# Cross-attention with residual, then a routed mixture-of-experts feed-forward layer

A Trainium2 kernel in raw Bass, and a series of changes to it. Each change is traced through the code, then its result is given.

Each engine runs its own program and every order between engines is an explicit semaphore count. The attention part is a software pipeline of 21 steps over 16 sequences, in which step `n` works on up to five sequences at lags 0, 1, 3, 4 and 5; PE writes scores into three two-bank `pairs`, while the small results that ACT and DVE read go to `act_bank` and `dve_bank`. ACT and DVE wait at the head of a step for PE's results in their bank before they read it, and PE waits for those reads before it writes the bank in the next step. DVE then picks an expert for each token, PE counts each token's rank, Pool scatters the rows into `rows_dram`, and SP loads them back as 23 tiles of 128 rows through a ring of `R` = 6 buffers. Five of these tiles are started from an early table, before the last group of sequences is routed, and the other 18 follow from a late table.

## The inputs

The reference program's inputs, by name, type and shape:

~~~text
x: float32 [16, 128, 128]
ctx_1024: float32 [16, 128, 128]
g_xattn: float32 [1]
g_ffn: float32 [1]
L0_xattn_Wq: float32 [128, 128]
L0_xattn_bq: float32 [128]
L0_xattn_Wk: float32 [128, 128]
L0_xattn_bk: float32 [128]
L0_xattn_Wv: float32 [128, 128]
L0_xattn_bv: float32 [128]
L0_xattn_Wo: float32 [128, 128]
L0_xattn_bo: float32 [128]
L0_ffn_gate_w: float32 [128, 8]
L0_ffn_gate_b: float32 [8]
L0_ffn_w1: float32 [8, 128, 512]
L0_ffn_b1: float32 [8, 512]
L0_ffn_w2: float32 [8, 512, 128]
L0_ffn_b2: float32 [8, 128]
~~~

## The kernel

This version passes the check below. Parts that the changes do not touch are left out, as marked.

~~~python
import numpy as np
import concourse.bass as bass
from concourse import mybir
from contextlib import ExitStack
SEQS, QLEN, D = 16, 128, 128
HEADS, HD = 16, 8
EXPERTS, HID = 8, 512
TOKENS = SEQS * QLEN
P = 128
CHUNK = 4
CT = CHUNK * QLEN
CHUNKS = SEQS // CHUNK
PAIRS = HEADS // 2
TERMS = 6
SLOTS = 8
HALVES = 2
ROWS = 64
RING = 2
NPART = 3
VW = HD + 1
VZ = 2 * VW
HC = HID // P
CAP = TOKENS + P
TILES = TOKENS // P + EXPERTS - 1
XW = D + EXPERTS
RW = 144
SCALE_AT, SHIFT_AT, TOKEN_AT = XW, XW + 1, XW + 2
WROW = HID + HC * D + HC
WARM = 10
EPS = 1e-5
GROUP = CHUNK
GROUPS = SEQS // GROUP
EARLY = -(-((SEQS - GROUP) * QLEN - EXPERTS * (P - 1)) // P)
LATE = TILES - EARLY
FIRST_PACK = (("wk", D), ("bk", 1), ("wq", D), ("bq", 1), ("ident", P), ("bv", 1))
VALUE_PACK = (("wv", D),)
LATE_PACK = (("wo", D), ("wog", EXPERTS), ("gate_w", EXPERTS), ("centre", P), ("wo_rows", D), ("bo_col", 1),
             ("expert_no", EXPERTS), ("region", EXPERTS), ("upto", EXPERTS * EXPERTS), ("tiles_no", TILES),
             ("token_no", SEQS), ("spare", RW))
HALF_PACK = (("identb", P), ("before", P))
ROW_PACK = (("bo", D), ("bog", EXPERTS), ("gate_b", EXPERTS), ("gates", 2))
TERM_PARTS = {"q": (0, 1, 2, 0, 1, 0), "k": (0, 0, 0, 1, 1, 2)}
def build(nc, io):
    fp32, bf16 = mybir.dt.float32, mybir.dt.bfloat16
    i32, u32 = mybir.dt.int32, mybir.dt.uint32
    ALU, ACT, AX = mybir.AluOpType, mybir.ActivationFunctionType, mybir.AxisListType
    ds = bass.ds
    rows_dram = nc.dram_tensor("rows_dram", [EXPERTS * CAP + P, RW], fp32, kind="Internal").ap()
    with ExitStack() as ctx:
        def sb(name, shape, dt=fp32):
            return ctx.enter_context(nc.sbuf_tensor(name, shape, dt))
        def sem(name):
            return ctx.enter_context(nc.semaphore(name))
# ... lines 54 to 56 left out
        def field(pack, fields, name, width=None):
            at = 0
            for n, w in fields:
                if n == name:
                    return packs[pack][:, at:at + (width or w)]
                at += w
# ... lines 63 to 119 left out
        R = 6
# ... lines 121 to 123 left out
        def take(n, place_):
            used[place_] += n
            assert used[place_] <= spaces[place_].shape[-1]
            return spaces[place_][:, used[place_] - n:used[place_]]
# ... lines 128 to 134 left out
        pairs = [ctx.enter_context(nc.psum_tensor(f"pair{i}", [P, 2 * CT], fp32)) for i in range(3)]
        act_bank, dve_bank = (ctx.enter_context(nc.psum_tensor(f"bank{i}", [P, CT], fp32)) for i in (6, 7))
# ... lines 137 to 159 left out
        s_v, s_vc = sem("v_projected"), sem("v_ready")
        s_gwp, s_gwc, s_gox, s_wog = (sem(n) for n in ("gate_centred", "gwc_ready", "gate_products_ready", "wog_ready"))
        s_xgp, s_xg, s_xb = sem("x_gate_products_ready"), sem("x_gate_ready"), sem("x_plus_bias_ready")
        s_pool, s_chain = sem("pool_own_order"), sem("dve_own_order")
        s_s1, s_mx, s_nm, s_mt, s_mtc = (sem(n) for n in (
            "score_halves_ready", "maxima_halves_taken", "max_split", "max_transposed", "max_copied"))
        s_mrow = [sem(f"max_rows_stored_{u}") for u in range(4)]
        s_s2, s_exp, s_pv, s_ot, s_ott = (sem(n) for n in (
            "shifted_halves_ready", "probs_halves_ready", "pv_done", "pv_evacuated", "pv_transposed"))
        s_rs, s_norm, s_ht, s_htc, s_wo, s_x1 = (sem(n) for n in (
            "sums_inverted", "heads_normalised", "heads_transposed", "headsT_ready", "output_projected", "x1_ready"))
        s_st2, s_ag2, s_veps2, s_rstd2 = (sem(n) for n in ("x1_stats_ready", "x1_moments_ready", "x1_veps_ready", "x1_rstd_ready"))
        s_shift, s_gexp, s_oh, s_before, s_rank, s_routed = (sem(n) for n in (
            "gate_logits_shifted", "gate_exp_ready", "choice_ready", "earlier_choices_summed", "ranks_ready",
            "row_places_ready"))
        s_scat, s_scat_last = sem("first_rows_scattered"), sem("last_rows_scattered")
        s_taba, s_tabb, s_padrow, s_pad = (sem(n) for n in ("early_table_ready", "late_table_ready", "pad_rows_ready", "pads_stored"))
        s_tile = [sem(f"tile_loaded_{u}") for u in range(R)]
        s_out = [sem(f"result_stored_{u}") for u in range(R)]
        s_wexp, s_b2g, s_w1 = sem("expert_weights_loaded"), sem("b2_gated"), sem("w1_in_place")
        s_z, s_tt, s_ttc, s_up, s_ra, s_rv, s_down, s_xb2, s_res = (sem(n) for n in (
            "rows_scaled", "rows_transposed", "rowsT_ready", "hidden_ready", "relu_by_act", "relu_by_dve",
            "expert_out_ready", "rows_with_b2_ready", "result_ready"))
        class Order:
            def __init__(self, eng, s):
                self.eng, self.sem, self.n = eng, s, 0
            def after(self, ins):
                self.n += 1
                ins.then_inc(self.sem, 1)
                self.eng.wait_ge(self.sem, self.n)
        def wait(eng, s, value):
            if value > 0:
                eng.wait_ge(s, value)
        def chunk(c):
            return slice(c * CHUNK, (c + 1) * CHUNK)
        def tok(u):
            return slice(u * QLEN, (u + 1) * QLEN)
        def seq_of(n):
            return n // CHUNK, tok(n % CHUNK)
        ALL_STACK = 16 * TERMS
        LAG_MT, LAG_S2, LAG_PV, LAG_HT = 1, 3, 4, 5
        STEPS = SEQS + LAG_HT
        FRONT_K, FRONT_Q, FRONT_G = {1: 2, 4: 3}, {2: 2, 5: 3}, {3: 2, 6: 3}
        MOMENTS = {9: 0, 13: 1, 17: 2}
        CHOOSE, WEIGH, PLACE = {10: 0, 14: 1, 18: 2}, {10: 0, 14: 1, 18: 2}, {11: 0, 15: 1, 19: 2}
        def items(n):
            return [n - lag if 0 <= n - lag < SEQS else None for lag in (0, LAG_MT, LAG_S2, LAG_PV, LAG_HT)]
        def pair_uses():
            for n in range(STEPS):
                q, _, s, _, _ = items(n)
                for t in range(HALVES):
                    if s is not None:
                        yield "shifted", s, t
                    if q is not None:
                        yield "score", q, t
                if n in FRONT_K:
                    yield "k", FRONT_K[n], 0
                if n in FRONT_Q:
                    yield "q", FRONT_Q[n], 0
# ... lines 219 to 221 left out
        def front_bank(n, c):
            if c < 2:
                return bank[{"k": (0, 3), "q": (2, 5)}[n][c]]
            return bank[2 * home[n, c, 0]]
        def turned_bank(c):
            return bank[(1, 4)[c]] if c < 2 else bank[2 * home["k", c, 0] + 1]
        def value_bank(c):
            return bank[(6, 7)[c]] if c < 2 else bank[2 * home["q", c, 0] + 1]
        def group(g):
            return slice(g * GROUP, (g + 1) * GROUP)
        def pad(eng, e):
            first = eng.value_load(pad_rows[0:1, e:e + 1], min_val=0, max_val=EXPERTS * CAP)
            eng.dma_start(rows_dram[ds(first, P), :], spare).then_inc(s_pad, 16)
        def out_place(t):
            if t < EARLY - 1:
                return bank[6][:, t * D:(t + 1) * D]
            return bank[5 + (t - EARLY + 1) % 2][:, 0:D]
        PADS_SP = 5
        block = ctx.enter_context(nc.Block())
        @block.sync
        def _(sp):
            def load_x(c):
                sp.dma_start(x[:, chunk(c), 0:D], io["x"][:, chunk(c), :]).then_inc(s_xin[c], 16)
            def load_ctx(c):
                sp.dma_start(ctxT[:, c * CT:(c + 1) * CT], io["ctxT"][:, c * CT:(c + 1) * CT]).then_inc(s_cin[c], 16)
            def slots(c):
                zeros = io["zeros"].to_broadcast([2 * HD, PAIRS * CT])
                for n, slot, source in (("k", 6, io["minus"]), ("k", 7, zeros), ("q", 6, zeros), ("q", 7, zeros)):
                    sp.dma_start(stack[n][slot:P:SLOTS, c].rearrange("r g t -> r (g t)"), source).then_inc(s_slots[c], 16)
            def fill(n, c, k):
                if k == 0:
                    sp.wait_ge(s_high[n], c + 1)
                elif k == 1 and c == 0:
                    sp.wait_ge(s_mid[n], 1)
                else:
                    sp.wait_ge(s_low[n], c + 1)
                for s in range(TERMS):
                    if TERM_PARTS[n][s] == k:
                        sp.dma_start(stack[n][s:P:SLOTS, c], part[n][c % RING][:, k, :]).then_inc(s_stack[n][c], 16)
            def fill_lower(n, c):
                fill(n, c, 1)
                fill(n, c, 2)
# ... lines 264 to 266 left out
            for c in range(2, CHUNKS):
                load_x(c)
                load_ctx(c)
            sp.wait_ge(s_clear["k"], 1)
            sp.dma_start(kst[6:P:32, 0].rearrange("r g t -> r (g t)"), io["minus"][0:2 * HD:4, :]).then_inc(s_slots[0], 16)
            fill("k", 0, 0)
            slots(1)
            fill_lower("k", 0)
            sp.wait_ge(s_clear["q"], 1)
            fill("q", 0, 0)
            fill_lower("q", 0)
# ... lines 278 to 284 left out
            for m in range(SEQS):
                c, u = seq_of(m)
                sp.wait_ge(s_mtc, m + 1)
                sp.dma_start(qst[6:P:32, c, :, u], nmaxT[m % 2][:, :]).then_inc(s_mrow[m % 4], 16)
                if m in later:
                    later[m]()
                if m == 11:
                    sp.dma_start(b2g[:, :, :].rearrange("p e d -> p (e d)"), io["b2"].to_broadcast([P, EXPERTS * D])).then_inc(s_b2, 16)
                    sp.wait_ge(s_late, 16)
                    sp.dma_start(rows_dram[EXPERTS * CAP:EXPERTS * CAP + P, :], spare).then_inc(s_spare, 16)
                if m >= SEQS - EXPERTS:
                    e = m - (SEQS - EXPERTS)
                    sp.dma_start(wexp[:, e, :], io["wexp"][e * P:(e + 1) * P, :]).then_inc(s_wexp, 16)
            def load_tile(t):
                first = sp.value_load(tab[0:1, TILES + t:TILES + t + 1], min_val=0, max_val=EXPERTS * CAP)
                wait(sp, s_out[t % R], 16 * (t // R))
                sp.dma_start(rows[t % R], rows_dram[ds(first, P), :]).then_inc(s_tile[t % R], 16)
            sp.wait_ge(s_taba, 1)
            sp.wait_ge(s_scat, 16 * (SEQS - GROUP))
            for t in range(EARLY):
                load_tile(t)
            sp.wait_ge(s_padrow, 1)
            for e in range(PADS_SP):
                pad(sp, e)
            sp.wait_ge(s_tabb, 1)
            sp.wait_ge(s_spare, 16)
            sp.wait_ge(s_pad, 16 * EXPERTS)
            sp.wait_ge(s_scat_last, 16 * GROUP)
            for t in range(EARLY, TILES):
                load_tile(t)
            for u in range(R):
                sp.wait_ge(s_out[u], 16 * len(range(u, TILES, R)))
        @block.gpsimd
        def _(pool):
            order = Order(pool, s_pool)
            G = nc.gpsimd
            order.after(G.memset(power[:, :], -0.5))
            G.memset(kst[:, 0].rearrange("p g t -> p (g t)").bitcast(fp32), 0.0).then_inc(s_clear["k"], 1)
            G.memset(vall[:, :, :, VW:VZ + VW], 0.0)
            G.memset(vall[:, :, :, VZ + VW + HD:2 * VZ], 1.0)
            G.memset(vall[:, :, :, HD:VW], 1.0).then_inc(s_vzero, 1)
            def powers(c):
                pool.wait_ge(s_veps, c + 1)
                order.after(G.tensor_tensor(rstd[:, chunk(c)], veps[:, chunk(c)], power[:, chunk(c)], ALU.pow))
                order.after(G.tensor_tensor(shift[:, chunk(c)], mv[:, chunk(c), 0], rstd[:, chunk(c)], ALU.mult))
                order.after(G.tensor_scalar(shift[:, chunk(c)], shift[:, chunk(c)], -1.0, 0.0, ALU.mult, ALU.add))
                G.tensor_tensor(std[:, chunk(c)], veps[:, chunk(c)], rstd[:, chunk(c)], ALU.mult).then_inc(s_shift1, 1)
            def normalise(c):
                wait(pool, s_xt, c - RING + 1)
                for b in range(CHUNK):
                    at = c * CHUNK + b
                    ins = G.tensor_scalar(xn[c % RING][:, b, :], x[:, at, 0:D], rstd[:, at:at + 1], shift[:, at:at + 1],
                                          ALU.mult, ALU.add)
                ins.then_inc(s_xn["pool"], 1)
# ... lines 339 to 345 left out
            def add_bias(c):
                if c == 0:
                    pool.wait_ge(s_gates, 1)
                    pool.wait_ge(s_wog, 1)
                    order.after(G.tensor_tensor(box, box, gates[:, 0:1].to_broadcast([P, XW]), ALU.mult))
                pool.wait_ge(s_xg, c + 1)
                G.tensor_tensor(x[:, chunk(c), :], x[:, chunk(c), :], box.unsqueeze(1).to_broadcast([P, CHUNK, XW]), ALU.add)\
                 .then_inc(s_xb, 1)
            def powers2(g):
                pool.wait_ge(s_veps2, g + 1)
                G.tensor_tensor(rstd2[:, group(g)], veps2[:, group(g)], power[:, group(g)], ALU.pow).then_inc(s_rstd2, 1)
            def sum_earlier(g):
                pool.wait_ge(s_oh, g)
                ones_of = chosenb[g - 1]
                order.after(G.tensor_tensor(earlier[g][:, :], ones_of[:, 0, :], ones_of[:, 1, :], ALU.add))
                order.after(G.tensor_tensor(earlier[g][:, :], earlier[g][:, :], ones_of[:, 2, :], ALU.add))
                if g > 1:
                    order.after(G.tensor_tensor(earlier[g][:, :], earlier[g][:, :], earlier[g - 1][:, :], ALU.add))
                G.tensor_tensor(earlier[g][:, :], earlier[g][:, :], ones_of[:, 3, :], ALU.add).then_inc(s_before, 1)
            def scatter(seqs):
                for t in seqs:
                    pool.wait_ge(s_routed, t // GROUP + 1)
                    pool.indirect_dma_start(rows_dram, bass.IndirectOffsetOnAxis(ap=rowpos[:, t:t + 1], axis=0),
                                            routed[:, t, :], None).then_inc(s_scat if t < SEQS - GROUP else s_scat_last, 16)
            powers(0)
            powers(1)
            normalise(1)
            lower_parts("k", 1)
            powers(2)
            powers(3)
            lower_parts("q", 1)
            normalise(2)
            for n in range(SEQS):
                pool.wait_ge(s_mx, HALVES * (n + 1))
                wait(pool, s_mt, n - 1)
                order.after(G.tensor_copy(nmax[n % 2][:, :, 0, :], smax[n % 2][:, :, :]))
                G.tensor_tensor(nmax[n % 2][:, :, 1, :], smax[n % 2][:, :, :], nmax[n % 2][:, :, 0, :], ALU.subtract)\
                 .then_inc(s_nm, 1)
                if n == 0:
                    add_bias(0)
                elif n == 1:
                    lower_parts("k", 2)
                elif n == 2:
                    lower_parts("q", 2)
                    normalise(3)
                elif n == 3:
                    add_bias(1)
                elif n == 4:
                    lower_parts("k", 3)
                elif n == 5:
                    lower_parts("q", 3)
                elif n == 6:
                    add_bias(2)
                elif n == 7:
                    add_bias(3)
                elif n == 9:
                    powers2(0)
                elif n == 11:
                    sum_earlier(1)
                elif n == 12:
                    scatter((0, 1))
                elif n == 13:
                    powers2(1)
                    scatter((2,))
                elif n == 14:
                    scatter((3,))
                elif n == 15:
                    sum_earlier(2)
            pool.wait_ge(s_b2, 16)
            scatter((4, 5, 6))
            powers2(2)
            scatter((7,))
            G.tensor_scalar(b2g[:, :, :].rearrange("p e d -> p (e d)"), b2g[:, :, :].rearrange("p e d -> p (e d)"),
                            gates[:, 1:2], 0.0, ALU.mult, ALU.add).then_inc(s_b2g, 1)
            sum_earlier(3)
            scatter((8, 9, 10, 11))
            powers2(3)
            scatter((12, 13, 14, 15))
            for t in range(TILES):
                pool.wait_ge(s_res, t + 1)
# ... lines 426 to 429 left out
        def _(act):
            A = nc.scalar.activation
# ... lines 432 to 440 left out
            def high(n, c):
                act.wait_ge(s_proj[n], c + 1)
                if c >= RING:
                    act.wait_ge(s_stack[n][c - RING], ALL_STACK)
                A(part[n][c % RING][:, 0, :], front_bank(n, c), ACT.Identity, bias=bk if n == "k" else bq)\
                    .then_inc(s_high[n], 1)
            def middle(n):
                act.wait_ge(s_rest[n], 1)
                A(part[n][0][:, 1, :], rest[n][0][:, :], ACT.Copy).then_inc(s_mid[n], 1)
            def turn_out(c):
                act.wait_ge(s_xt, c + 1)
                wait(act, s_xg, c - RING + 1)
                A(xnT[c % RING][:, :], turned_bank(c), ACT.Copy).then_inc(s_xtc, 1)
# ... lines 454 to 488 left out
            def gate_exp(g):
                act.wait_ge(s_shift, g + 1)
                A(escore[:, group(g), :], shifted[:, group(g), :], ACT.Exp).then_inc(s_gexp, 1)
            for n in range(STEPS):
                q, m, s, v, h = items(n)
                if s is not None:
                    exponent(s, 0)
                if v is not None:
                    act.wait_ge(s_pv, v + 1)
                if m is not None:
                    act.wait_ge(s_mt, m + 1)
                if h is not None:
                    act.wait_ge(s_ht, h + 1)
                if v is not None:
                    wait(act, s_ott, v - 1)
                    A(oT[v % 2][:, :, :], pv_out, ACT.Copy).then_inc(s_ot, 1)
                if m is not None:
                    wait(act, s_mrow[m % 4], 16 * (m // 4))
                    if m >= 2:
                        act.wait_ge(s_mrow[(m - 2) % 4], 16 * ((m - 2) // 4 + 1))
                    A(nmaxT[m % 2][:, :], max_turned, ACT.Copy).then_inc(s_mtc, 1)
                if h is not None:
                    wait(act, s_wo, h)
                    A(headsT[:, :], heads_turned, ACT.Identity, bias=bv).then_inc(s_htc, 1)
                if s is not None:
                    exponent(s, 1)
                if n in FRONT_K:
                    high("k", FRONT_K[n])
                    turn_out(FRONT_K[n])
                if n in FRONT_Q:
                    high("q", FRONT_Q[n])
                    values(FRONT_Q[n])
                if n in CHOOSE:
                    gate_exp(CHOOSE[n])
            def copy_w1(t):
                e = act.value_load(tab[0:1, t:t + 1], min_val=0, max_val=EXPERTS - 1)
                A(w1cur[t % R], wexp[:, ds(e, 1), HC * D:WROW].rearrange("p a w -> p (a w)"), ACT.Copy).then_inc(s_w1, 1)
            def scale_rows(t):
                act.wait_ge(s_tile[t % R], 16 * (t // R + 1))
                wait(act, s_tt, t - R + 1)
                A(scaled[t % R], rows[t % R][:, 0:D], ACT.Identity, bias=rows[t % R][:, SHIFT_AT:SHIFT_AT + 1],
                  scale=rows[t % R][:, SCALE_AT:SCALE_AT + 1]).then_inc(s_z, 1)
            def turn_rows(t):
                act.wait_ge(s_tt, t + 1)
                wait(act, s_up, t - R + 1)
                A(rowsT[t % R], bank[0][:, 0:P], ACT.Copy).then_inc(s_ttc, 1)
            def relu(t):
                act.wait_ge(s_up, t + 1)
                wait(act, s_down, t - R + 1)
                for c in range(HC if t < EARLY else HC - 1):
                    ins = A(hidT[t % R][:, c, :], bank[1 + t % 2][:, c * P:(c + 1) * P], ACT.Relu,
                            bias=w1cur[t % R][:, HID + c:HID + c + 1])
                ins.then_inc(s_ra, 1)
# ... lines 542 to 558 left out
        def _(dve):
            order = Order(dve, s_chain)
            V = nc.vector
# ... lines 562 to 576 left out
            def take_rest(n, c):
                dve.wait_ge(s_high[n], c + 1)
                wait(dve, s_low[n], c - RING + 1)
                V.scalar_tensor_tensor(out=rest[n][c % RING][:, :], in0=front_bank(n, c), scalar=bk if n == "k" else bq,
                                       in1=part[n][c % RING][:, 0, :], op0=ALU.add, op1=ALU.subtract).then_inc(s_rest[n], 1)
            def low_part(n):
                dve.wait_ge(s_mid[n], 1)
                V.tensor_tensor(part[n][0][:, 2, :], rest[n][0][:, :], part[n][0][:, 1, :], ALU.subtract).then_inc(s_low[n], 1)
            def x_gate(c, where):
                V.tensor_tensor(x[:, chunk(c), D:XW], where.rearrange("p (t e) -> p t e", e=EXPERTS),
                                std[:, chunk(c)].unsqueeze(2).to_broadcast([P, CHUNK, EXPERTS]), ALU.mult).then_inc(s_xg, 1)
# ... lines 588 to 621 left out
            def moments(j):
                dve.wait_ge(s_x1, j + 1)
                V.bn_stats(stats2[:, j, :], routed[:, j, 0:D]).then_inc(s_st2, 1)
            def gather_moments(j):
                dve.wait_ge(s_st2, j + 1)
                V.bn_aggr(mv2[:, j, :], stats2[:, j, :]).then_inc(s_ag2, 1)
            def second_veps(g):
                dve.wait_ge(s_ag2, GROUP * (g + 1))
                V.tensor_scalar(veps2[:, group(g)], mv2[:, group(g), 1], EPS, None, ALU.add).then_inc(s_veps2, 1)
            GE = [P, GROUP, EXPERTS]
            def wide(a):
                return a.unsqueeze(2).to_broadcast(GE)
            def all_rows(a):
                return a.unsqueeze(1).to_broadcast(GE)
            def choose(g):
                of = group(g)
                dve.wait_ge(s_rstd2, g + 1)
                order.after(V.tensor_tensor(logit[:, of, :], routed[:, of, D:XW], wide(rstd2[:, of]), ALU.mult))
                order.after(V.tensor_tensor(logit[:, of, :], logit[:, of, :], all_rows(gate_b), ALU.add))
                for t in range(g * GROUP, (g + 1) * GROUP):
                    ins = V.max(top[:, t, :], logit[:, t, :])
                order.after(ins)
                V.tensor_tensor(shifted[:, of, :], top[:, of, :], top[:, of, 0:1].to_broadcast(GE), ALU.subtract)\
                 .then_inc(s_shift, 1)
                for t in range(g * GROUP, (g + 1) * GROUP):
                    ins = V.max_index(found[:, t, :], top[:, t, :], logit[:, t, :])
                order.after(ins)
                order.after(V.tensor_copy(best2[:, of, :], found[:, of, 0:2]))
                order.after(V.tensor_tensor(apart[:, of], best2[:, of, 1], best2[:, of, 0], ALU.subtract))
            def weigh(g):
                of = group(g)
                dve.wait_ge(s_gexp, g + 1)
                order.after(V.scalar_tensor_tensor(out=lead[:, of], in0=escore[:, of, 1], scalar=0.0, in1=apart[:, of],
                                                   op0=ALU.is_gt, op1=ALU.mult))
                order.after(V.scalar_tensor_tensor(out=pickno[:, of], in0=lead[:, of], scalar=0.0, in1=best2[:, of, 0],
                                                   op0=ALU.max, op1=ALU.add))
                V.tensor_tensor(chosenb[g][:, 0:GROUP, :], all_rows(expert_no), wide(pickno[:, of]), ALU.is_equal)\
                 .then_inc(s_oh, 1)
                V.reduce_sum(esum[:, of], escore[:, of, :], axis=AX.X)
                V.scalar_tensor_tensor(out=w_a[:, of], in0=lead[:, of], scalar=0.0, in1=escore[:, of, 1],
                                       op0=ALU.is_gt, op1=ALU.mult)
                order.after(V.scalar_tensor_tensor(out=w_b[:, of], in0=lead[:, of], scalar=0.0, in1=escore[:, of, 0],
                                                   op0=ALU.is_le, op1=ALU.mult))
                V.reciprocal(erec[:, of], esum[:, of])
                order.after(V.tensor_tensor(weight[:, of], w_a[:, of], w_b[:, of], ALU.add))
                order.after(V.tensor_tensor(weight[:, of], weight[:, of], erec[:, of], ALU.mult))
                order.after(V.tensor_tensor(routed[:, of, SCALE_AT], weight[:, of], rstd2[:, of], ALU.mult))
                V.scalar_tensor_tensor(out=routed[:, of, SHIFT_AT], in0=mv2[:, of, 0], scalar=-1.0, in1=routed[:, of, SCALE_AT],
                                       op0=ALU.mult, op1=ALU.mult)
            def to_places(g):
                of = group(g)
                order.after(V.tensor_tensor(hit[:, of, :], ranks[:, 0:GROUP, :], all_rows(region), ALU.add))
                if g == GROUPS - 1:
                    V.tensor_tensor(pad_rows[:, :], region[0:1, :], ranks[0:1, GROUP, :], ALU.add).then_inc(s_padrow, 1)
                if g >= GROUPS - 2:
                    V.tensor_scalar(count_i[:, :], ranks[:, GROUP, :], float(P - 1 if g == GROUPS - 1 else 0), None, ALU.add)
                order.after(V.tensor_tensor(hit[:, of, :], hit[:, of, :], chosenb[g][:, 0:GROUP, :], ALU.mult))
                order.after(V.reduce_sum(place[:, of], hit[:, of, :], axis=AX.X))
                V.tensor_copy(rowpos[:, of], place[:, of]).then_inc(s_routed, 1)
            E88 = [P, EXPERTS, EXPERTS]
            def past_ends(tiles, of_each):
                shape = [P, tiles, EXPERTS]
                order.after(V.tensor_tensor(tab8[:, :, :], upto, of_each.unsqueeze(1).to_broadcast(E88), ALU.mult))
                order.after(V.reduce_sum(ends[:, :], tab8[:, :, :], axis=AX.X))
# ... lines 686 to 691 left out
            def early_table():
                order.after(V.tensor_scalar(count_i[:, :], count_i[:, :], 7, None, ALU.arith_shift_right))
                order.after(V.tensor_copy(full[:, :], count_i[:, :]))
                order.after(V.tensor_scalar(adjust[:, :], full[:, :], -float(P), float(CAP), ALU.mult, ALU.add))
                past_ends(EARLY, full[:, :])
                V.tensor_scalar(tab[:, 0:EARLY], tile_e[0:1, 0:EARLY], float(EXPERTS - 1), None, ALU.min)
                V.scalar_tensor_tensor(out=tab[:, TILES:TILES + EARLY], in0=tiles_no[0:1, 0:EARLY], scalar=float(P),
                                       in1=tile_r[0:1, 0:EARLY], op0=ALU.mult, op1=ALU.add).then_inc(s_taba, 1)
                order.after(V.tensor_tensor(behind[:, :], full[:, :], ends[:, :], ALU.subtract))
                order.after(V.tensor_scalar(behind[:, :], behind[:, :], float(EARLY), 0.0, ALU.add, ALU.max))
                order.after(V.tensor_tensor(done[:, 0:EXPERTS], behind[:, :], full[:, :], ALU.min))
                order.after(V.tensor_tensor(behind[:, :], done[:, 1:EXPERTS + 1], done[:, 0:EXPERTS], ALU.subtract))
                V.tensor_scalar(first_at[:, :], done[:, 0:1], float(P), None, ALU.mult)
            def late_table():
                order.after(V.tensor_scalar(count_i[:, :], count_i[:, :], 7, None, ALU.arith_shift_right))
                order.after(V.tensor_copy(left[:, :], count_i[:, :]))
                order.after(V.tensor_tensor(left[:, :], left[:, :], done[:, 0:EXPERTS], ALU.subtract))
                order.after(V.tensor_tensor(adjust[:, :], behind[:, :], left[:, :], ALU.subtract))
                order.after(V.tensor_scalar(adjust[:, :], adjust[:, :], float(P), float(CAP), ALU.mult, ALU.add))
                past_ends(LATE, left[:, :])
                order.after(V.tensor_scalar(tile_at[:, :], tiles_no[:, 0:LATE], float(P), first_at[:, 0:1], ALU.mult, ALU.add))
                order.after(V.tensor_tensor(tile_r[:, :], tile_at[:, :], tile_r[:, :], ALU.add))
                V.tensor_scalar(tab[:, EARLY:TILES], tile_e[0:1, :], float(EXPERTS - 1), None, ALU.min)
                V.tensor_scalar(tab[:, TILES + EARLY:2 * TILES], tile_r[0:1, :], float(EXPERTS * CAP), None, ALU.min)\
                 .then_inc(s_tabb, 1)
            for n in range(STEPS):
                q, m, s, v, h = items(n)
# ... lines 719 to 721 left out
                if 0 <= j < SEQS:
                    moments(j)
                if q is not None:
                    maxima(q, 0)
                if 0 <= j < SEQS:
                    gather_moments(j)
                if q is not None:
                    maxima(q, 1)
                if n in MOMENTS:
                    second_veps(MOMENTS[n])
                if n in FRONT_K:
                    take_rest("k", FRONT_K[n])
                if n in FRONT_Q:
                    take_rest("q", FRONT_Q[n])
                if v is not None:
                    dve.wait_ge(s_ott, v + 1)
                if h is not None:
                    dve.wait_ge(s_wo, h + 1)
                if n in FRONT_G:
                    dve.wait_ge(s_xgp, FRONT_G[n] - 1)
                if n in PLACE:
                    dve.wait_ge(s_rank, PLACE[n] + 1)
                if v is not None:
                    V.reciprocal(rsum[:, :, :], turned[:, :, :, HD]).then_inc(s_rs, 1)
                    dve.wait_ge(s_rs, v + 1)
                    wait(dve, s_ht, v)
                    V.tensor_tensor(heads_out[:, :, :, :], turned[:, :, :, 0:HD],
                                    rsum[:, :, :].unsqueeze(3).to_broadcast([P, PAIRS, 2, HD]), ALU.mult).then_inc(s_norm, 1)
                if h is not None:
                    dve.wait_ge(s_xb, h // CHUNK + 1)
                    V.scalar_tensor_tensor(out=routed[:, h, 0:XW], in0=projected, scalar=gates[:, 0:1], in1=x[:, h, :],
                                           op0=ALU.mult, op1=ALU.add).then_inc(s_x1, 1)
                if n in FRONT_G:
                    x_gate(FRONT_G[n], gate_x)
                if n in WEIGH:
                    weigh(WEIGH[n])
                if n in PLACE:
                    to_places(PLACE[n])
            moments(SEQS - 1)
            gather_moments(SEQS - 1)
            second_veps(GROUPS - 1)
            early_table()
            choose(GROUPS - 1)
            weigh(GROUPS - 1)
            dve.wait_ge(s_rank, GROUPS)
            to_places(GROUPS - 1)
            late_table()
            def copy_w1(t):
                e = dve.value_load(tab[0:1, t:t + 1], min_val=0, max_val=EXPERTS - 1)
                wait(dve, s_up, t - R + 1)
                wait(dve, s_ra, t - R + 1)
                V.tensor_copy(w1cur[t % R], wexp[:, ds(e, 1), HC * D:WROW].rearrange("p a w -> p (a w)")).then_inc(s_w1, 1)
            def add_b2(t):
                e = dve.value_load(tab[0:1, t:t + 1], min_val=0, max_val=EXPERTS - 1)
                dve.wait_ge(s_tile[t % R], 16 * (t // R + 1))
                wait(dve, s_out[t % R], 16 * (t // R))
                V.tensor_tensor(result[t % R], rows[t % R][:, 0:D], b2g[:, ds(e, 1), :].rearrange("p a d -> p (a d)"), ALU.add)\
                 .then_inc(s_xb2, 1)
            def relu(t):
                dve.wait_ge(s_up, t + 1)
                dve.wait_ge(s_w1, t + 1)
                c = HC - 1
                V.tensor_scalar(hidT[t % R][:, c, :], bank[3 + t % 2][:, 0:P], w1cur[t % R][:, HID + c:HID + c + 1], 0.0,
                                ALU.add, ALU.max).then_inc(s_rv, 1)
            def add_out(t):
                dve.wait_ge(s_down, max(t + 1, EARLY - 1))
                dve.wait_ge(s_xb2, t + 1)
                V.scalar_tensor_tensor(out=result[t % R], in0=out_place(t), scalar=gates[:, 1:2], in1=result[t % R],
                                       op0=ALU.mult, op1=ALU.add).then_inc(s_res, 1)
            dve.wait_ge(s_tabb, 1)
            dve.wait_ge(s_b2g, 1)
            dve.wait_ge(s_w1, EARLY)
            copy_w1(EARLY)
            for t in range(EARLY):
                add_b2(t)
            for t in range(EARLY):
                add_out(t)
            for t in range(EARLY, TILES + 2):
                if t + 1 < TILES:
                    copy_w1(t + 1)
                if t < TILES:
                    add_b2(t)
                if EARLY <= t - 1 < TILES:
                    relu(t - 1)
                if EARLY <= t - 2 < TILES:
                    add_out(t - 2)
        @block.tensor
        def _(pe):
            M, T = nc.tensor.matmul, nc.tensor.transpose
            def project_k(c):
                pe.wait_ge(s_cin[c], 16)
                M(front_bank("k", c), wk, ctxT[:, c * CT:(c + 1) * CT], start=True, stop=True).then_inc(s_proj["k"], 1)
            def turn_x(c):
                for t in range(CHUNK):
                    ins = T(turned_bank(c)[:, t * P:(t + 1) * P], xn[c % RING][:, t, :], ident)
                ins.then_inc(s_xt, 1)
            def project_q(c):
                pe.wait_ge(s_xtc, c + 1)
                M(front_bank("q", c), wq, xnT[c % RING][:, :], start=True, stop=True).then_inc(s_proj["q"], 1)
            def project_v(c):
                for b in range(CHUNK):
                    at = c * CHUNK + b
                    ins = M(value_bank(c)[:, b * D:(b + 1) * D], ctxT[:, at * QLEN:(at + 1) * QLEN], wv, start=True, stop=True)
                ins.then_inc(s_v, 1)
            def gate_of_x(c, where):
                for b in range(CHUNK):
                    ins = M(where[:, b * EXPERTS:(b + 1) * EXPERTS], xnT[c % RING][:, tok(b)], gate_w, start=True, stop=True)
                return ins
# ... lines 830 to 853 left out
            def rows64(hp):
                return slice(ROWS * hp, ROWS * (hp + 1))
# ... lines 856 to 874 left out
            def scores(q, t):
                c, u = seq_of(q)
                if q % CHUNK == 0 and t == 0:
                    for n in "kq":
                        pe.wait_ge(s_stack[n][c], ALL_STACK)
                    pe.wait_ge(s_slots[c], 64 if c else 16)
                pair_free(("score", q, t))
                out = pairs[home["score", q, t]]
# ... lines 883 to 898 left out
            def rank(g):
                pe.wait_ge(s_oh, g + 1)
                M(ranks, before, chosenb[g][:, :, :], start=True, stop=False)
                if g:
                    pe.wait_ge(s_before, g)
                    M(ranks, onesb[:, :], earlier[g][:, :].unsqueeze(1).to_broadcast([P, GROUP + 1, EXPERTS]), start=False, stop=False)
                for b in range(GROUP):
                    ins = M(ranks[:, b + 1:, :], onesb[:, :], chosenb[g][:, b:b + 1, :].to_broadcast([P, GROUP - b, EXPERTS]),
                            start=False, stop=b == GROUP - 1)
                ins.then_inc(s_rank, 1)
            for n in range(STEPS):
                q, m, s, v, h = items(n)
# ... lines 911 to 914 left out
                if m is not None or v is not None or h is not None:
                    if n == LAG_MT:
                        pe.wait_ge(s_azero, 1)
                    wait(pe, s_ot, min(n - LAG_PV, SEQS))
                    wait(pe, s_mtc, min(n - LAG_MT, SEQS))
                    wait(pe, s_htc, n - LAG_HT)
                if v is not None:
                    pe.wait_ge(s_exp, HALVES * (v + 1))
# ... lines 923 to 929 left out
                if m is not None:
                    pe.wait_ge(s_nm, m + 1)
                    T(max_turned, nmax[m % 2][:, :, :, :].rearrange("p h s g -> p (h s g)"), identb).then_inc(s_mt, 1)
                if h is not None:
                    pe.wait_ge(s_norm, h + 1)
                    T(heads_turned, heads_out[:, :, :, :].rearrange("p j r d -> p (j r d)"), ident).then_inc(s_ht, 1)
                if s is not None:
                    shifted_scores(s, 1)
# ... lines 938 to 950 left out
                if v is not None or h is not None or n in FRONT_G or n in PLACE:
                    pe.wait_ge(s_vc, 2)
                    wait(pe, s_norm, min(n - LAG_PV, SEQS))
                    wait(pe, s_x1, n - LAG_HT)
                    wait(pe, s_xg, len([k for k in FRONT_G if k < n]) + 2)
                    wait(pe, s_routed, len([k for k in PLACE if k < n]))
                if v is not None:
                    pe.wait_ge(s_ot, v + 1)
# ... lines 959 to 961 left out
                if h is not None:
                    pe.wait_ge(s_htc, h + 1)
                    M(projected, headsT[:, :], wox, start=True, stop=True).then_inc(s_wo, 1)
                if n in FRONT_G:
                    gate_of_x(FRONT_G[n], gate_x).then_inc(s_xgp, 1)
                if n in PLACE:
                    rank(PLACE[n])
            pe.wait_ge(s_x1, SEQS)
            pe.wait_ge(s_routed, GROUPS - 1)
            rank(GROUPS - 1)
            pe.wait_ge(s_wexp, 16 * EXPERTS)
            def turn_rows(t):
                pe.wait_ge(s_z, t + 1)
                wait(pe, s_ttc, t)
                T(bank[0][:, 0:P], scaled[t % R], ident).then_inc(s_tt, 1)
            def up(t):
                pe.wait_ge(s_ttc, t + 1)
                pe.wait_ge(s_w1, t + 1)
                wait(pe, s_ra, t - 1)
                wait(pe, s_rv, t - 1 - EARLY)
                for c in range(HC):
                    out = bank[1 + t % 2][:, c * P:(c + 1) * P] if t < EARLY or c < HC - 1 else bank[3 + t % 2][:, 0:P]
                    ins = M(out, w1cur[t % R][:, c * P:(c + 1) * P], rowsT[t % R], start=True, stop=True)
                ins.then_inc(s_up, 1)
            def down(t):
                e = pe.value_load(tab[0:1, t:t + 1], min_val=0, max_val=EXPERTS - 1)
                if t >= EARLY:
                    pe.wait_ge(s_res, t - 1)
                    pe.wait_ge(s_rv, t - EARLY + 1)
                pe.wait_ge(s_ra, t + 1)
                for c in range(HC):
                    ins = M(out_place(t), hidT[t % R][:, c, :], wexp[:, ds(e, 1), c * D:(c + 1) * D].rearrange("p a d -> p (a d)"),
                            start=c == 0, stop=c == HC - 1)
                ins.then_inc(s_down, 1)
            for t in range(TILES + 2):
                if t == EARLY:
                    pe.wait_ge(s_tabb, 1)
                if t < TILES:
                    turn_rows(t)
# ... lines 1001 to 1004 left out
def kernel(x, ctx_1024, g_xattn, g_ffn, L0_xattn_Wq, L0_xattn_bq, L0_xattn_Wk, L0_xattn_bk, L0_xattn_Wv, L0_xattn_bv,
# ... lines 1006 to 1013 left out
    def by_parity(w):
        return w.reshape(PAIRS, 2, HD, -1).transpose(1, 2, 0, 3).reshape(D, -1)
# ... lines 1016 to 1020 left out
    values = {
# ... lines 1022 to 1028 left out
        "expert_no": np.tile(e.astype(f), (P, 1)), "region": np.tile((e * CAP).astype(f), (P, 1)),
        "upto": np.tile((e[None, :] <= e[:, None]).astype(f).reshape(1, -1), (P, 1)),
        "tiles_no": np.tile(np.arange(TILES, dtype=f), (P, 1)),
# ... lines 1032 to 1044 left out
    for name, v in arrays.items():
        v = np.ascontiguousarray(v)
        feed[f"in_{name}"] = v
        io[name] = nc.dram_tensor(f"in_{name}", v.shape, mybir.dt.from_np(v.dtype), kind="ExternalInput").ap()
    io["out"] = nc.dram_tensor("out", [TOKENS, D], mybir.dt.float32, kind="ExternalOutput").ap()
# ... lines 1050 to 1053 left out
~~~

## The check

Each version is built for the chip and then run in the instruction-level simulator with its race detector on. The run must end, and the outputs must be finite and agree with the reference within bounds. A version can fail by a data race (a PSUM bank conflict among them), a semaphore race, a deadlock, NaN or inf, wrong values, a read of memory that it has not written, or a refusal by the build. The simulator fills memory that was never written with NaN and refuses most reads of bytes that still belong to an earlier tile.

## Change 1, to the kernel above

~~~diff
--- before.py
+++ after.py
@@ -784,11 +784,10 @@
                 V.tensor_scalar(hidT[t % R][:, c, :], bank[3 + t % 2][:, 0:P], w1cur[t % R][:, HID + c:HID + c + 1], 0.0,
                                 ALU.add, ALU.max).then_inc(s_rv, 1)
             def add_out(t):
-                dve.wait_ge(s_down, max(t + 1, EARLY - 1))
+                dve.wait_ge(s_down, t + 1)
                 dve.wait_ge(s_xb2, t + 1)
                 V.scalar_tensor_tensor(out=result[t % R], in0=out_place(t), scalar=gates[:, 1:2], in1=result[t % R],
                                        op0=ALU.mult, op1=ALU.add).then_inc(s_res, 1)
-            dve.wait_ge(s_tabb, 1)
             dve.wait_ge(s_b2g, 1)
             dve.wait_ge(s_w1, EARLY)
             copy_w1(EARLY)
~~~

The change makes `add_out(t)` wait for `s_down` at `t + 1` instead of `max(t + 1, EARLY - 1)`, and drops the DVE wait on `s_tabb` before `copy_w1(EARLY)`. Two things are to be checked: whether PE is not writing `bank[6]` while `add_out` reads another slice of it, and whether the late entries of `tab` have landed before DVE's `value_load` in `copy_w1(EARLY)` reads them.

`EARLY` is 520 / 128 rounded up, so 5, and `out_place(t)` puts tiles 0 to 3 into four slices of `bank[6]`. PE's `down(t)` raises `s_down` once per tile, and for `t < EARLY` it waits for no `s_res`. With `dve.wait_ge(s_down, t + 1)`, `add_out(0)` may read at count 1 while `down(1)` to `down(3)` write the same bank. That is a fault, but in DVE's program it stands behind `copy_w1(EARLY)` and five `add_b2` calls, so the other place is met first.

`late_table` writes `tab[:, EARLY:TILES]` without `order.after` and without an increment; only the instruction after it raises `s_tabb`. DVE now waits for `s_b2g`, which Pool raises after `scatter((7,))`, and for `s_w1` at 5, ACT's early copies. Neither counts that write. `copy_w1(EARLY)` then loads `tab[0:1, t:t + 1]` at `t` = 5, its first element. The Trainium skill, "VectorE: DVE Perf Modes", says that same-engine order does not make such a read safe, so the load races with the write.

Verdict: it fails with a data race.

Result: the version failed with a data race.

~~~text
RaceCondition: Single-core race (core 0)
READ(tab) without proper synchronization with prior op WRITE(tab) which is DVE instruction #325, but this READ is only synchronized with DVE instructions through #324.
Prior Instruction I-2270 : DVE TensorScalarPtr wait:S[dve_own_order]>=94 out=[dt.int32@tab_set+5:[[46, 1], [1, 18]]] in=[dt.float32@tile_e_set:[[18, 1], [1, 18]], 7] op0=AluOpType.min reverse0=False op1=AluOpType.bypass reverse1=False apply_transpose=False is_tensor_scalar_addr=False is_scalar_tensor_tensor=False is_tensor_tensor_scan=False negate_second_output=False 
Current Instruction I-2275 : DVE TensorLoad wait:S[w1_in_place]>=5 out=[R[DVE_tmp_load_tab_2274]] in=[dt.int32@tab_set+5:[[46, 1], [1, 1]]] 
~~~

## Change 2, to the kernel above

~~~diff
--- before.py
+++ after.py
@@ -752,6 +752,7 @@
                     V.scalar_tensor_tensor(out=routed[:, h, 0:XW], in0=projected, scalar=gates[:, 0:1], in1=x[:, h, :],
                                            op0=ALU.mult, op1=ALU.add).then_inc(s_x1, 1)
                 if n in FRONT_G:
+                    dve.wait_ge(s_xgp, FRONT_G[n] - 1)
                     x_gate(FRONT_G[n], gate_x)
                 if n in WEIGH:
                     weigh(WEIGH[n])
@@ -763,7 +764,6 @@
             early_table()
             choose(GROUPS - 1)
             weigh(GROUPS - 1)
-            dve.wait_ge(s_rank, GROUPS)
             to_places(GROUPS - 1)
             late_table()
             def copy_w1(t):
~~~

The change adds a DVE wait on `s_xgp` just before `x_gate` and removes the wait for `s_rank` at `GROUPS` before the last `to_places`. Two things are to be checked: whether the matmuls of `rank(GROUPS - 1)` have finished before `to_places(GROUPS - 1)` reads `ranks`, and whether `s_xgp` reaches `FRONT_G[n] - 1` without PE needing a later DVE increment.

`rank(GROUPS - 1)` is six matmuls into `ranks`: one with `before`, one with `earlier[g]`, and four in the loop over `GROUP`. Only the last raises `s_rank`, to 4. PE starts them at `pe.wait_ge(s_oh, g + 1)`, a count of 4 that `weigh(3)` supplies. DVE goes on through `weigh(3)`, where `order.after` waits only for DVE's own `s_chain`, and enters `to_places(3)`. Its first instruction reads `ranks[:, 0:GROUP, :]`. The highest `s_rank` count DVE has waited for is 3, at step 19.

So DVE reads while PE may still be adding into the same bank: the ranks can be partial, and the two accesses can collide. The Trainium skill, "PSUM — Partial Sum Buffer", says that the hardware neither arbitrates nor stalls there.

PE raises `s_xgp` at steps 3 and 6, and `FRONT_G[n] - 1` is 1 and 2. The head of the same DVE step already waits for the same count, so the added wait blocks nothing. The version breaks at `ranks`.

Verdict: it fails with a data race.

Result: the version failed with a data race.

~~~text
PsumBankConflict: PSUM bank conflict (core 0): DVE READ(bank7) and the earlier PE WRITE(bank7) both use PSUM bank 7, partitions 0-31, and nothing orders them: the earlier instruction is PE instruction #940 and engine DVE is only synchronized with PE instructions through #934. Two engines may not access one 2048-byte PSUM bank within the same 32-partition quadrant at the same time, reads included and whether or not their bytes overlap (here partitions 0-127 on PE and 0-127 on DVE): the bank is one single-ported RAM per partition and the hardware does not arbitrate. On trn2 the NEFF runs to completion and NRT reports TRAINIUM_NC_ERROR_TYPE_PSUM_COLLISION (NRT_EXEC_COMPLETED_WITH_ERR, code 1004), a colliding read can return corrupted data and a colliding Activation or DVE write is mostly dropped; measured for every pairing of a PE write, an Activation read or write and a DVE read or write in one block, clean across quadrants and across banks. Order the two with a semaphore wait, or put them on different banks. (neuron-cc's scheduler fences such pairs, in a pass concourse does not run; Tile serializes the accesses to each PSUM bank.)
[cut]
~~~

## Change 3, to the kernel above

This one passes the check and is taken as given; a later change starts from it.

~~~diff
--- before.py
+++ after.py
@@ -197,11 +197,11 @@
         def seq_of(n):
             return n // CHUNK, tok(n % CHUNK)
         ALL_STACK = 16 * TERMS
-        LAG_MT, LAG_S2, LAG_PV, LAG_HT = 1, 3, 4, 5
+        LAG_MT, LAG_S2, LAG_PV, LAG_HT = 1, 2, 3, 4
         STEPS = SEQS + LAG_HT
         FRONT_K, FRONT_Q, FRONT_G = {1: 2, 4: 3}, {2: 2, 5: 3}, {3: 2, 6: 3}
-        MOMENTS = {9: 0, 13: 1, 17: 2}
-        CHOOSE, WEIGH, PLACE = {10: 0, 14: 1, 18: 2}, {10: 0, 14: 1, 18: 2}, {11: 0, 15: 1, 19: 2}
+        MOMENTS = {8: 0, 12: 1, 16: 2}
+        CHOOSE, WEIGH, PLACE = {9: 0, 13: 1, 17: 2}, {9: 0, 13: 1, 17: 2}, {10: 0, 14: 1, 18: 2}
         def items(n):
             return [n - lag if 0 <= n - lag < SEQS else None for lag in (0, LAG_MT, LAG_S2, LAG_PV, LAG_HT)]
         def pair_uses():
@@ -398,18 +398,18 @@
                     add_bias(2)
                 elif n == 7:
                     add_bias(3)
-                elif n == 9:
+                elif n == 8:
                     powers2(0)
+                elif n == 10:
+                    sum_earlier(1)
                 elif n == 11:
-                    sum_earlier(1)
+                    scatter((0, 1))
                 elif n == 12:
-                    scatter((0, 1))
-                elif n == 13:
                     powers2(1)
                     scatter((2,))
+                elif n == 13:
+                    scatter((3,))
                 elif n == 14:
-                    scatter((3,))
-                elif n == 15:
                     sum_earlier(2)
             pool.wait_ge(s_b2, 16)
             scatter((4, 5, 6))
@@ -503,11 +503,13 @@
                     wait(act, s_ott, v - 1)
                     A(oT[v % 2][:, :, :], pv_out, ACT.Copy).then_inc(s_ot, 1)
                 if m is not None:
+                    act.wait_ge(s_mt, m + 1)
                     wait(act, s_mrow[m % 4], 16 * (m // 4))
                     if m >= 2:
                         act.wait_ge(s_mrow[(m - 2) % 4], 16 * ((m - 2) // 4 + 1))
                     A(nmaxT[m % 2][:, :], max_turned, ACT.Copy).then_inc(s_mtc, 1)
                 if h is not None:
+                    act.wait_ge(s_ht, h + 1)
                     wait(act, s_wo, h)
                     A(headsT[:, :], heads_turned, ACT.Identity, bias=bv).then_inc(s_htc, 1)
                 if s is not None:
~~~

## Change 4, on top of change 3

~~~diff
--- before.py
+++ after.py
@@ -503,13 +503,11 @@
                     wait(act, s_ott, v - 1)
                     A(oT[v % 2][:, :, :], pv_out, ACT.Copy).then_inc(s_ot, 1)
                 if m is not None:
-                    act.wait_ge(s_mt, m + 1)
                     wait(act, s_mrow[m % 4], 16 * (m // 4))
                     if m >= 2:
                         act.wait_ge(s_mrow[(m - 2) % 4], 16 * ((m - 2) // 4 + 1))
                     A(nmaxT[m % 2][:, :], max_turned, ACT.Copy).then_inc(s_mtc, 1)
                 if h is not None:
-                    act.wait_ge(s_ht, h + 1)
                     wait(act, s_wo, h)
                     A(headsT[:, :], heads_turned, ACT.Identity, bias=bv).then_inc(s_htc, 1)
                 if s is not None:
@@ -672,6 +670,7 @@
                                        op0=ALU.mult, op1=ALU.mult)
             def to_places(g):
                 of = group(g)
+                dve.wait_ge(s_rank, g + 1)
                 order.after(V.tensor_tensor(hit[:, of, :], ranks[:, 0:GROUP, :], all_rows(region), ALU.add))
                 if g == GROUPS - 1:
                     V.tensor_tensor(pad_rows[:, :], region[0:1, :], ranks[0:1, GROUP, :], ALU.add).then_inc(s_padrow, 1)
~~~

The change removes the ACT waits on `s_mt` and `s_ht` directly before the two copies and adds a DVE wait on `s_rank` inside `to_places`. Two things are to be checked: whether the waits at the head of ACT's step order the reads of `max_turned` and `heads_turned` after PE's transposes, and whether `s_rank` reaches `g + 1` without PE needing anything DVE does after that wait.

In each ACT step that makes these copies, `act.wait_ge(s_mt, m + 1)` and `act.wait_ge(s_ht, h + 1)` stand at the head, ahead of the `pv_out` copy and so ahead of both other copies. PE raises `s_mt` once per transpose into `max_turned` and `s_ht` once per transpose into `heads_turned`, so these counts include this step's transposes. In step `n` PE first waits for `s_mtc` at `n - 1`, capped at 16, and `s_htc` at `n - 4`, which are all the copies of earlier steps. Both reads lie between the write they need and the next one.

`to_places` runs for groups 0, 1 and 2 at steps 10, 14 and 18. The heads of those steps hold `dve.wait_ge(s_rank, PLACE[n] + 1)`, for 1, 2 and 3; `dve.wait_ge(s_rank, GROUPS)` precedes group 3. The added wait asks for the same counts, already reached. PE's `rank(g)` needs `s_oh` at `g + 1` from `weigh(g)`, `s_before` at `g` from Pool, and `s_routed` from earlier groups only. `weigh(g)` precedes `to_places(g)` in DVE's program, so no circle closes.

Verdict: it passes the check.

Result: the version passed the check.

## Change 5, on top of change 4

~~~diff
--- before.py
+++ after.py
@@ -670,7 +670,6 @@
                                        op0=ALU.mult, op1=ALU.mult)
             def to_places(g):
                 of = group(g)
-                dve.wait_ge(s_rank, g + 1)
                 order.after(V.tensor_tensor(hit[:, of, :], ranks[:, 0:GROUP, :], all_rows(region), ALU.add))
                 if g == GROUPS - 1:
                     V.tensor_tensor(pad_rows[:, :], region[0:1, :], ranks[0:1, GROUP, :], ALU.add).then_inc(s_padrow, 1)
@@ -749,6 +748,7 @@
                     V.tensor_tensor(heads_out[:, :, :, :], turned[:, :, :, 0:HD],
                                     rsum[:, :, :].unsqueeze(3).to_broadcast([P, PAIRS, 2, HD]), ALU.mult).then_inc(s_norm, 1)
                 if h is not None:
+                    dve.wait_ge(s_wo, h + 1)
                     dve.wait_ge(s_xb, h // CHUNK + 1)
                     V.scalar_tensor_tensor(out=routed[:, h, 0:XW], in0=projected, scalar=gates[:, 0:1], in1=x[:, h, :],
                                            op0=ALU.mult, op1=ALU.add).then_inc(s_x1, 1)
~~~

The change removes the `s_rank` wait inside `to_places` and adds a DVE wait on `s_wo` just before the read of `projected`. Two things are to be checked: whether every call of `to_places`, in the loop and after it, still follows a wait for `s_rank` at `g + 1`, and whether `s_wo` reaches `h + 1` without PE needing a later DVE increment.

`to_places` has two call sites. In the loop it runs at the `PLACE` steps 10, 14 and 18 for groups 0, 1 and 2. The head of each such step executes `dve.wait_ge(s_rank, PLACE[n] + 1)`, that is 1, 2 and 3, before the step's reads of `ranks`. After the loop, `dve.wait_ge(s_rank, GROUPS)` asks for 4 just before `to_places(GROUPS - 1)`. PE raises `s_rank` on the last matmul of each `rank(g)`, and its matmuls complete in program order. All four calls read `ranks` after their own count of `g + 1`.

PE raises `s_wo` once per sequence, at step `n = h + 4`. Before that it waits for `s_norm` at `n - 3` and `s_x1` at `n - 4`, both supplied by DVE steps up to `n - 1`, and for `s_htc` at `h + 1` from ACT. ACT's copy needs the transpose of `heads_out`, which DVE normalised for this sequence at step `n - 1`. The head of DVE's step already waits for `s_wo` at `h + 1`, so the added line finds the count reached and holds nothing back.

Verdict: it passes the check.

Result: the version passed the check.

## Change 6, on top of change 4

~~~diff
--- before.py
+++ after.py
@@ -670,7 +670,6 @@
                                        op0=ALU.mult, op1=ALU.mult)
             def to_places(g):
                 of = group(g)
-                dve.wait_ge(s_rank, g + 1)
                 order.after(V.tensor_tensor(hit[:, of, :], ranks[:, 0:GROUP, :], all_rows(region), ALU.add))
                 if g == GROUPS - 1:
                     V.tensor_tensor(pad_rows[:, :], region[0:1, :], ranks[0:1, GROUP, :], ALU.add).then_inc(s_padrow, 1)
@@ -753,6 +752,7 @@
                     V.scalar_tensor_tensor(out=routed[:, h, 0:XW], in0=projected, scalar=gates[:, 0:1], in1=x[:, h, :],
                                            op0=ALU.mult, op1=ALU.add).then_inc(s_x1, 1)
                 if n in FRONT_G:
+                    dve.wait_ge(s_xgp, FRONT_G[n] - 1)
                     x_gate(FRONT_G[n], gate_x)
                 if n in WEIGH:
                     weigh(WEIGH[n])
~~~

The change removes the `s_rank` wait inside `to_places` and adds a DVE wait on `s_xgp` just before `x_gate`. Two things are to be checked: whether a wait for `s_rank` at `g + 1` still precedes the read of `ranks` for every group, the last included, and whether `s_xgp` reaches `FRONT_G[n] - 1` without PE needing a DVE increment that comes after the added wait.

`ranks` is read by `to_places`, at steps 10, 14 and 18 for groups 0, 1 and 2, and once after the loop for group 3. At the three steps DVE's head executes `dve.wait_ge(s_rank, PLACE[n] + 1)`, with counts 1, 2 and 3. Ahead of the last call stands `dve.wait_ge(s_rank, GROUPS)`, count 4. PE attaches the increment to the last matmul of `rank(g)`, and matmuls complete in program order, so each count covers all of that group's writes.

PE raises `s_xgp` at steps 3 and 6, and `FRONT_G[n] - 1` is 1 and 2 there. At step 6 PE first needs `s_norm` at 3, `s_x1` at 2 and `s_xg` at 3. DVE normalises one sequence in each of steps 3, 4 and 5, adds to `s_x1` in steps 4 and 5, and runs `x_gate` at step 3, all ahead of step 6. At step 3 PE asks for `s_xg` at 2 and no count of `s_norm` or `s_x1`. The head of the same DVE step already holds the same `s_xgp` wait, so the added one finds its count reached.

Verdict: it passes the check.

Result: the version passed the check.
